# A change to a kernel

A Trainium2 kernel in raw Bass. Each change is traced through the code before it is run; then its result is given, and at the end why.

## The inputs

The reference program's inputs, by name, type and shape:

~~~text
L0_attn_x: float32 [1, 1024, 512]
L0_attn_wq_a: float32 [128, 512]
L0_attn_q_a_ln_w: float32 [128]
L0_attn_wq_b: float32 [4096, 128]
L0_attn_wkv_a: float32 [96, 512]
L0_attn_kv_a_ln_w: float32 [32]
L0_attn_wkv_b: float32 [6144, 32]
L0_attn_wo: float32 [512, 4096]
L0_ffn_gate_w: int32 [1376, 512]
L0_ffn_gate_s: float32 [1]
L0_ffn_up_w: int32 [1376, 512]
L0_ffn_up_s: float32 [1]
L0_ffn_down_w: int32 [512, 1376]
L0_ffn_down_s: float32 [1]
L0_c: float32 [1, 512]
L0_wmod: float32 [512, 3072]
~~~

## The kernel

This version passes the check below. Parts that the changes do not touch are left out, as marked.

~~~python
import concourse.bass as bass
from concourse import mybir
from concourse.alu_op_type import AluOpType as ALU
from contextlib import ExitStack
import math
import numpy as np
F32 = mybir.dt.float32
F32R = mybir.dt.float32r
BF16 = mybir.dt.bfloat16
I32 = mybir.dt.int32
ACT = mybir.ActivationFunctionType
AX = mybir.AxisListType
P = 128
S, D, H = 1024, 512, 32
R, L, HALF = 128, 32, 32
NOPE, VD = 64, 128
I = 1376
G, HG = 8, 4
KR = 2 * HALF + L
KD = D // P
NS = S // P
QB = 512
NQB = S // QB
NC, IT = I // P, I % P
NCH = NC + 1
EPS_RMS, EPS_LN = 1e-6, 1e-5
FLOOR = 0.25
MASKED = -1e30
STEPS = [(qb, kt) for qb in range(NQB) for kt in range((qb + 1) * QB // P)]
NSTEP = len(STEPS)
ADDS = [s for s in range(NSTEP) if STEPS[s][1] > 0]
NADD = len(ADDS)
ROWS = R + KR + 2 * HALF
KV = R + 2 * HALF
COLUMN_PARTS, ROW_PARTS = [1, 0, 4, 3], [2, 5]
def maxima_parts():
    parts = []
    for qt in range(NS):
        for lo in range(0, (qt + 1) * P, 512):
            w = min(512, (qt + 1) * P - lo)
            n = 512 // w
            parts += [(qt, lo, w, h, n) for h in range(0, HG, n)]
    return sorted(parts, key=lambda part: (part[0] >= NS // 2, part[3] + part[4]))
PARTS = maxima_parts()
HANDED = (1,)
def softmax_scale():
    m = 0.1 * math.log(128.0) + 1.0
    return (NOPE + 2 * HALF) ** -0.5 * m * m
def width(s):
    qb, kt = STEPS[s]
    return min(QB, (qb + 1) * QB - kt * P)
def units_of(s):
    return width(s) // P
def first_tile(s):
    return (STEPS[s][0] + 1) * QB // P - units_of(s)
EXPS = [(s, i, min(2, units_of(s) - i)) for s in range(NSTEP) for i in range(0, units_of(s), 2)]
NEXP = len(EXPS)
FIRST_EXP = [min(e for e in range(NEXP) if EXPS[e][0] == s) for s in range(NSTEP)]
LAST_EXP = [max(e for e in range(NEXP) if EXPS[e][0] == s) for s in range(NSTEP)]
DIAGONALS = [s for s in range(NSTEP) if first_tile(s) == STEPS[s][1]]
UNITS = [(s, i) for s in range(NSTEP) for i in range(units_of(s))]
NUNIT = len(UNITS)
VALUE_LAG, ADD_LAG = 3, 2
HELD = [s for s in range(NSTEP - 1) if units_of(s) == 2]
def due(n, lag, held=()):
    after = [s + 1 if s in held else s for s in range(NSTEP)]
    return [((n - lag) // NUNIT * -1, s) for s in range(NSTEP)
            if UNITS.index((after[s], units_of(after[s]) - 1)) == (n - lag) % NUNIT]
VALUES = [due(n, VALUE_LAG, HELD) for n in range(NUNIT)]
SUMS = [due(n, ADD_LAG) for n in range(NUNIT)]
LATE_VALUES = [s for n in range(NUNIT) for ago, s in VALUES[n] if ago]
LATE_SUMS = [s for n in range(NUNIT) for ago, s in SUMS[n] if ago]
def blocks_of(qb):
    return (qb + 1) * QB // P
# ... lines 75 to 84 left out
        self.lnq, self.bias = sem("lnq_scaled"), sem("projection_bias")
# ... lines 86 to 89 left out
        self.pj, self.ss, self.rt, self.inv = sem("projected"), sem("squares"), sem("rms_roots"), sem("rms_inverse")
        self.cr, self.kr, self.t2 = sem("latents_read"), sem("key_made"), sem("latents_turned")
        self.qh, self.ql = sem("latents_high"), sem("latents_low")
        self.wf, self.wh, self.wl = sem("w_folded"), sem("w_high"), sem("w_low")
        self.side, self.free = sem("side_filled"), [sem(f"side_bank{b}_free") for b in range(3)]
# ... lines 95 to 122 left out
        self.lnq = take("lnq", [P, 1])
# ... lines 124 to 153 left out
        self.inverse = take("inverse", [P, QB // L])
        self.RT = take("RT", [P, 4, 512])
        self.RE = take("RE", [P, 2, 512])
        self.WP = take("WP", [P, 2 * P])
# ... lines 158 to 160 left out
        self.WF = take("WF", [P, 3 * P])
# ... lines 162 to 181 left out
        self.key = take("key", [P, 2, KR])
# ... lines 183 to 231 left out
    def take(self, name, shape, dt=F32):
        size = 2 if dt == BF16 else 4
        for n in shape[1:]:
            size *= n
        offset = self.at
        self.at += (size + 31) // 32 * 32
        assert self.at <= 229344, name
        return self.nc.alloc_sbuf_tensor_at(name, shape, dt, offset=offset)
    def hidden_part(self, hl, b):
        whole = self.Q[:, b, hl].rearrange("p f h q -> p (f h q)")
        lo = whole.shape[1] // 2 if b == 0 else 0
        return whole[:, lo:lo + NCH * P].rearrange("p (c n) -> p c n", n=P)
    def key_parts(self, b):
        return self.key[:, b].rearrange("p (n c) -> p c n", c=3)
    def slot(self, s):
        qb, kt = STEPS[s]
        return self.SUM[qb] if kt == 0 else self.PR[:, ADDS.index(s) % 2]
    def out_of(self, g, qb):
        return self.attn[:, g, qb * QB:(qb + 1) * QB]
QUERY_PLACES = [(0.10, ("w", 0), 0.5), (0.105, ("w", 1), 0.15), (0.11, ("w", 2), 0.15), (0.26, ("even", 0), 1.2),
                (0.29, ("odd", 0), 1.2), (0.34, ("lat", 0), 1.3), (0.38, ("split", 0), 0.0),
                (0.47, ("even", 1), 1.2), (0.50, ("odd", 1), 1.2), (0.55, ("lat", 1), 1.3), (0.60, ("split", 1), 0.0)]
WINDOW_US = 57.0
SLACK = 0.04
def maxima_places(begin, end):
    cost = [0.14 + w * n / 960 for _, _, w, _, n in PARTS]
    places = [(begin + (end - begin) * sum(cost[:k]) / sum(cost), ("part", k), cost[k]) for k in range(len(PARTS))]
    return places + [(end + 0.02, ("join",), 0.1), (end + 0.07, ("rows",), 0.3)]
def group_places(g, places):
    return [(place, (name[0], g) + name[1:], 0.0 if name[0] in ("even", "odd") and g in HANDED else busy)
            for place, name, busy in places]
def window_table(w):
    places = []
    if w == G - 1:
        places += group_places(w, [(0.06 + 0.1 * m, ("fold", m), 1.3) for m in range(G)])
        places += group_places(w, [(0.3 + 0.3 * n, ("gate", n), 2.5) for n in range(2)])
        places += group_places(w, [(0.38 + 0.06 * (KD * n + d), ("mod", 2 + n, d), 0.6) for n in range(2) for d in range(KD)])
    else:
        places += group_places(w + 1, maxima_places(0.04, 0.78))
        if w < G - 2:
            places += group_places(w + 2, QUERY_PLACES)
    if w > 0:
        places += [(0.15, ("den", w - 1, 1), 0.7), (0.16, ("inv", w - 1, 1), 0.8), (0.24, ("norm", w - 1, 1), 0.0)]
    places += [(0.42, ("den", w, 0), 0.7), (0.43, ("inv", w, 0), 0.8), (0.50, ("norm", w, 0), 0.0)]
    places.sort(key=lambda x: x[0])
    table = []
    free = 0.0
    for n in range(NUNIT):
        place = (n + 1) / NUNIT
        for ago, s in SUMS[n]:
            if s in ADDS:
                free = max(free, place) + (HG * width(s) / 960 + 0.07) / WINDOW_US
        names = []
        while places and (n == NUNIT - 1 or max(places[0][0], free - SLACK) <= place):
            _, name, busy = places.pop(0)
            names.append(name)
            free = max(free, place) + busy / WINDOW_US
        table.append(names)
    return table
TABLES = [window_table(w) for w in range(G)]
FIRST_FOLDS = [("w", 0, i) for i in range(3)]
FIRST_QUERIES = [[(kind, 0, hf) for kind in ("even", "odd", "lat", "split")] for hf in range(2)]
INPUT_STEPS = {2: FIRST_FOLDS, NS - 3: FIRST_QUERIES[0][0:2], NS - 2: FIRST_QUERIES[0][2:4], NS - 1: [("modrow", 0, 0)]}
FIRST_MAXIMA = [("modrow", 0, 1)]
FIRST_MAXIMA += [key for _, key, _ in sorted(group_places(0, maxima_places(0.04, 0.84)) + group_places(1, QUERY_PLACES),
                                             key=lambda x: x[0])]
BANKED = ("w", "even", "odd", "lat", "part", "rows", "den", "fold", "modrow")
def side_turns():
    order = sum(INPUT_STEPS.values(), []) + FIRST_QUERIES[1] + FIRST_MAXIMA
    for w in range(G):
        for names in TABLES[w]:
            order += names
    order.append(("den", G - 1, 1))
    return {key: n for n, key in enumerate(key for key in order if key[0] in BANKED)}
TURN = side_turns()
DEN0 = {w: TURN[("den", w, 0)] for w in range(G)}
DEN1 = {w: TURN[("den", w, 1)] for w in range(G)}
def bank_of(turn):
    return 5 + turn % 3
def freed(key):
    return TURN[key] // 3 + 1
def sp_program(nc, t, out, M, S_):
    sp = nc.sync
    def wait_free(engine, key):
        engine.wait_ge(S_.free[TURN[key] % 3], freed(key))
    def load_columns(n):
        sp.dma_start(M.mod_c[n], t["wmod_c"][n]).then_inc(S_.wm[n], 16)
    def load_rows(n):
        sp.wait_ge(S_.mc, n + 1)
        sp.dma_start(M.mod_r[n], t["wmod_r"][n]).then_inc(S_.wm[4 + n], 16)
    def load_weights(g):
        if g > 0:
            sp.wait_ge(S_.wl, g)
        sp.dma_start(M.WP[:], t["wq_pe"][g]).then_inc(S_.w, 16)
        sp.dma_start(M.WN[:].rearrange("p h r -> p (h r)"), t["wq_nope"][g]).then_inc(S_.w, 16)
        sp.dma_start(M.WK[:].rearrange("p h r -> p (h r)"), t["wk"][g]).then_inc(S_.w, 16)
    def send_queries(g, hf):
        cols = slice(hf * QB, hf * QB + QB)
        sp.wait_ge(S_.tl, 2 * g + hf + 1)
        if g > 1:
            sp.wait_ge(S_.sc, NEXP * (g - 2) + (FIRST_EXP[4] if hf == 0 else NEXP))
        for h in range(HG):
            sp.dma_start(M.Q[0:KR, g % 2, :, hf, h, :].bitcast(F32),
                         M.TQ[h * L:(h + 1) * L, :, :, cols].bitcast(F32)).then_inc(S_.q[hf][h], 16)
    def send_maxima(g):
        wait_free(sp, ("rows", g))
        sp.dma_start(M.Q[KR:KR + 1, g % 2, 0].rearrange("p f h (n q) -> p (f h n) q", q=P).bitcast(F32),
                     M.NM[:].bitcast(F32)).then_inc(S_.nd, 16)
    def load_wo(m):
        if m >= 2:
            sp.wait_ge(S_.side, TURN[("fold", G - 1, m - 2)] + 1)
        sp.dma_start(M.WO[m % 2], t["wo"][m].rearrange("p (h d) -> p h d", h=HG)).then_inc(S_.wo[m % 2], 16)
    def load_chunk(ch):
        b, m = ch % 2, P if ch < NC else IT
        for k, name in ((0, "gate_w"), (1, "up_w")):
            sp.dma_start(M.WI[:, b, k, :, 0:m], t[name][:, :, ch * P:ch * P + m]).then_inc(S_.fw[b], 16)
        sp.dma_start(M.DI[0:m, b, :], t["down_w"][ch * P:ch * P + m, :]).then_inc(S_.fw[b], 16)
# ... lines 349 to 406 left out
def pe_program(nc, M, PS, S_):
    pe = nc.tensor
    def mod_rows(n, dst):
        pe.wait_ge(S_.wm[4 + n], 16)
        pe.wait_ge(S_.scb, 1)
        for k in range(KD):
            ins = pe.matmul(dst, M.scb[:, k, :], M.mod_r[n][:, k, :], start=(k == 0), stop=(k == KD - 1))
        return ins
    def shift_projected():
        pe.wait_ge(S_.wa, 16)
        pe.wait_ge(S_.mc, 2)
        for k in range(KD):
            ins = pe.matmul(PS[0:1, 5, 0:ROWS], M.mod_col[:, 1, k:k + 1], M.WA[:, k, :], start=(k == 0), stop=(k == KD - 1))
        ins.then_inc(S_.m, 1)
    def turn_inputs(st):
        b = st % 2
        pe.wait_ge(S_.xn, st + 1)
        if st >= 2:
            pe.wait_ge(S_.lo, st - 1)
        for d in range(KD):
            ins = pe.transpose(PS[:, b, d * P:(d + 1) * P], M.x[:, st, d * P:(d + 1) * P], M.ident[:])
        ins.then_inc(S_.tr, 1)
    def project_inputs(st):
# ... lines 430 to 435 left out
        for n, (h, w) in enumerate(((M.hH[:, st], M.WAH), (M.hL[st], M.WAH), (M.hH[:, st], M.WAL))):
            if n == 2:
                pe.wait_ge(S_.wal, 1)
            for k in range(KD):
                pe.matmul(PS[:, 2 + b, 0:ROWS], h[:, k, :], w[:, k, :], start=(n == 0 and k == 0), stop=False)
        pe.wait_ge(S_.one, 2)
        pe.wait_ge(S_.bias, 2)
        for hl in range(2):
            ins = pe.matmul(PS[:, 2 + b, 0:ROWS], M.oner[:], M.bias[:, hl, :], start=False, stop=hl == 1)
        ins.then_inc(S_.pj, 1)
    def turn_latents(st):
        b = st % 2
        half = PS[:, 4, :]
        pe.wait_ge(S_.kr, st + 1)
        if st >= 1:
            pe.wait_ge(S_.ql, st)
        pe.transpose(half[:, 0:P], M.qn[:, b, :], M.ident[:])
        pe.transpose(half[0:KR, P:2 * P], M.key[:, b, :], M.ident[:]).then_inc(S_.t2, 1)
    def side_bank(turn):
        if turn >= 3:
            pe.wait_ge(S_.free[turn % 3], turn // 3)
        return PS[:, bank_of(turn), :]
    def fold_nope(g, i):
        bank = side_bank(TURN[("w", g, i)])
        pe.wait_ge(S_.w, 48 * (g + 1))
        for h in ((0, 1), (2,), (3,))[i]:
            ins = pe.matmul(bank[:, h * L:(h + 1) * L], M.WN[:, h, :], M.WK[:, h, :], start=True, stop=True)
        ins.then_inc(S_.side, 1)
    def project_queries(kind, g, hf):
        block = ("even", "odd", "lat").index(kind)
        cols = slice(hf * 512, hf * 512 + 512)
        bank = side_bank(TURN[(kind, g, hf)])
        pe.wait_ge(S_.wl, g + 1)
        if g == 0:
            pe.wait_ge(S_.ql, NS // 2 * (hf + 1))
        for k, (w, q) in enumerate(((M.WH, M.QNH), (M.WL, M.QNH), (M.WH, M.QNL))):
            ins = pe.matmul(bank, w[:, block * P:(block + 1) * P], q[:, cols], start=(k == 0), stop=(k == 2))
        ins.then_inc(S_.side, 1)
    def maxima_part(g, k):
        qt, lo, w, h0, n = PARTS[k]
        bank = side_bank(TURN[("part", g, k)])
        diagonal = (qt + 1) * P == lo + w
        qs = slice(qt % 4 * P, qt % 4 * P + P)
        for i in range(n):
            pe.wait_ge(S_.q[qt // 4][h0 + i], 16 * (g + 1))
            ins = pe.matmul(bank[:, i * w:(i + 1) * w], M.Q[0:KR, g % 2, 0, qt // 4, h0 + i, qs],
                            M.KH[0:KR, lo:lo + w], start=(i == 0), stop=(i == n - 1 and not diagonal))
        if diagonal:
            corner = bank[:, 0:n * w].rearrange("p (h k) -> p h k", k=w)[:, :, w - P:]
            ins = pe.matmul(corner, M.identb[:], M.maskb[:].unsqueeze(1).broadcast_to([P, n, P]), start=False, stop=True)
        ins.then_inc(S_.side, 1)
    def maxima_rows(g):
        bank = side_bank(TURN[("rows", g)])
        pe.wait_ge(S_.nm, g + 1)
        pe.transpose(bank[0:HG * NS, 0:P], M.NMa[:].rearrange("p f h n -> p (f h n)"), M.ident[:]).then_inc(S_.side, 1)
    def denominator(w, qb):
        bank = side_bank((DEN0, DEN1)[qb][w])
        pe.wait_ge(S_.ad, NADD * w + (3 if qb == 0 else NADD))
        for h in range(HG):
            ins = pe.matmul(bank[h * L:(h + 1) * L, :], M.ones[:], M.SUM[qb][:, h, :], start=True, stop=True)
        ins.then_inc(S_.side, 1)
    def fold_values(m):
        bank = side_bank(TURN[("fold", G - 1, m)])
        pe.wait_ge(S_.wv, 16)
        pe.wait_ge(S_.wo[m % 2], 16 * (m // 2 + 1))
        for h in range(HG):
            ins = pe.matmul(bank[h * L:(h + 1) * L, :], M.WV[:, m, h, :], M.WO[m % 2][:, h, :], start=True, stop=True)
        ins.then_inc(S_.side, 1)
    def side(key):
        kind, g = key[0:2]
        if kind == "w":
            fold_nope(g, key[2])
        elif kind in ("even", "odd", "lat"):
            project_queries(kind, g, key[2])
        elif kind == "part":
            maxima_part(g, key[2])
        elif kind == "rows":
            maxima_rows(g)
        elif kind == "den":
            denominator(g, key[2])
        elif kind == "modrow":
            mod_rows(key[2], side_bank(TURN[key])).then_inc(S_.side, 1)
        elif kind == "fold":
            fold_values(key[2])
    def keep_busy(times):
        for _ in range(times):
            pe.matmul(PS[:, 3, :], M.maskb[:], M.identb[:].unsqueeze(1).broadcast_to([P, HG, P]), start=True, stop=True)
    def scores(w, s, i):
        qb, kt = STEPS[s]
        e = FIRST_EXP[s] + i // 2
        turn = NEXP * w + e
        if i % 2 == 0 and turn >= 2:
            pe.wait_ge(S_.p, turn - 1)
        if s == 0 and i == 0:
            pe.wait_ge(S_.nd, 16 * (w + 1))
        ks = slice(kt * P, (kt + 1) * P)
        q0 = (first_tile(s) + i) * P - qb * QB
        qs = slice(q0, q0 + P)
        dst = PS[:, 2 * (turn % 2) + i % 2, :]
        diagonal = i == 0 and s in DIAGONALS
        pe.matmul(dst, M.KH[0:KR + 1, ks], M.Q[0:KR + 1, w % 2, 0, qb, :, qs], start=True, stop=False)
        pe.matmul(dst, M.KL[0:KR, ks], M.Q[0:KR, w % 2, 0, qb, :, qs], start=False, stop=False)
# ... lines 538 to 542 left out
    def values(w, s):
        qb, kt = STEPS[s]
        wd = width(s)
        pe.wait_ge(S_.p, NEXP * w + LAST_EXP[s] + 1)
        if kt == 0 and 2 * w + qb > 0:
            pe.wait_ge(S_.o, 2 * w + qb)
        for h in range(HG):
            ins = pe.matmul(PS[h * L:(h + 1) * L, 4, QB - wd:QB], M.V[:, kt, :], M.slot(s)[:, h, 0:wd],
                            start=(kt == 0), stop=(kt == blocks_of(qb) - 1))
        ins.then_inc(S_.pv, 1)
# ... lines 553 to 563 left out
        for key in INPUT_STEPS.get(st, ()):
            side(key)
    for key in FIRST_QUERIES[1]:
# ... lines 567 to 570 left out
    for key in FIRST_MAXIMA:
# ... lines 572 to 588 left out
    def products(st):
        b = st % 2
        pe.wait_ge(S_.al, st + 1)
        if st >= 2:
            pe.wait_ge(S_.yr, st - 1)
        for n, (a, w) in enumerate(((M.AH, M.MH), (M.AL, M.MH), (M.AH, M.ML))):
            for g in range(G):
                ins = pe.matmul(PS[:, b, :], a[:, b, g, :], w[:, g, :], start=(n == 0 and g == 0), stop=(n == 2 and g == G - 1))
        ins.then_inc(S_.y, 1)
    def turn_hidden(st):
        b = st % 2
        pe.wait_ge(S_.xn2, st + 1)
        if st >= 2:
            pe.wait_ge(S_.full2, st - 1)
        for d in range(KD):
            ins = pe.transpose(PS[:, 2 + b, d * P:(d + 1) * P], M.xn2[:, b, d * P:(d + 1) * P], M.ident[:])
        ins.then_inc(S_.tr2, 1)
    for b in range(3):
        pe.wait_ge(S_.free[b], (len(TURN) + 2 - b) // 3)
    for st in range(NS):
        products(st)
# ... lines 610 to 628 left out
    def down(st):
        b = st % 2
        if st >= 2:
            pe.wait_ge(S_.yr2, st - 1)
        for rest, chunks in ((0, range(NC)), (1, (NC,))):
            pe.wait_ge(S_.hl, 2 * st + 1 + rest)
            k = IT if rest else P
            for n, (a, w) in enumerate(((M.HH, M.DH), (M.HL, M.DH), (M.HH, M.DL))):
                for ch in chunks:
                    ins = pe.matmul(PS[:, b, :], a[b][0:k, ch, :], w[0:k, ch, :],
                                    start=(n == 0 and ch == 0), stop=(n == 2 and rest == 1))
        ins.then_inc(S_.y2, 1)
# ... lines 641 to 646 left out
def act_program(nc, t, M, PS, S_):
# ... lines 648 to 653 left out
    def root(st):
        act.wait_ge(S_.mv, 2 * st + 2)
        act.activation(M.rstd[:, st:st + 1], M.mv[:, st, 1:2], ACT.Sqrt, bias=M.eps[:, 1:2]).then_inc(S_.sq, 1)
    def weights_modulated():
        act.wait_ge(S_.wa, 16)
        act.wait_ge(S_.mc, 1)
        for k in range(KD):
            ins = act.activation(M.WAH[:, k, :], M.WA[:, k, :], ACT.Copy, scale=M.mod_col[:, 0, k:k + 1])
        ins.then_inc(S_.wah, 1)
    def normalise_input(st):
        act.wait_ge(S_.rs, 2 * st + 2)
        act.activation(M.x[:, st, :], M.x[:, st, :], ACT.Identity, scale=M.rstd[:, st:st + 1],
                       bias=M.shift[:, st:st + 1]).then_inc(S_.xn, 1)
    def h_high(st):
        act.wait_ge(S_.tr, st + 1)
        act.activation(M.hH[:, st].rearrange("p k n -> p (k n)"), PS[:, st % 2, :], ACT.Copy).then_inc(S_.hi, 1)
    def roots(st):
        b = st % 2
        bank = PS[:, 2 + b, :]
        act.wait_ge(S_.pj, st + 1)
        if st >= 2:
            act.wait_ge(S_.cr, st - 1)
        act.activation(M.squares[:, b, 0:R], bank[:, 0:R], ACT.Square, scale=R ** -0.5,
                       accum_out=M.ms[:, b, 0:1]).then_inc(S_.ss, 1)
        act.activation(M.squares[:, b, R:], bank[:, KV:KV + L], ACT.Square, scale=L ** -0.5,
                       accum_out=M.ms[:, b, 1:2]).then_inc(S_.ss, 1)
        act.wait_ge(S_.ss, 2 * st + 2)
        act.activation(M.rms[:, b, :], M.ms[:, b, :], ACT.Sqrt, bias=M.eps[:, 0:1]).then_inc(S_.rt, 1)
    def latents_high(st):
        b = st % 2
        cols = slice(st * P, (st + 1) * P)
        half = PS[:, 4, :]
        act.wait_ge(S_.t2, st + 1)
        act.activation(M.QNH[:, cols], half[:, 0:P], ACT.Copy)
        act.activation(M.KH[0:KR, cols], half[0:KR, P:2 * P], ACT.Copy).then_inc(S_.qh, 1)
    def weights_high(g):
        act.wait_ge(S_.wf, g + 1)
        for i in range(3):
            act.wait_ge(S_.free[TURN[("w", g, i)] % 3], freed(("w", g, i)))
        act.activation(M.WH[:], M.WF[:], ACT.Copy).then_inc(S_.wh, 1)
    def queries_copied(kind, g, hf):
        turn = TURN[(kind, g, hf)]
        act.wait_ge(S_.side, turn + 1)
        act.wait_ge(S_.re, 2 * (2 * g + hf))
        act.activation(M.RT[:, ("even", "odd").index(kind), :], PS[:, bank_of(turn), :], ACT.Copy).then_inc(
            S_.free[turn % 3], 1)
    def latent_high(g, hf):
        turn = TURN[("lat", g, hf)]
        cols = slice(hf * 512, hf * 512 + 512)
        for h in range(HG):
            act.wait_ge(S_.q[hf][h], 16 * g)
        act.wait_ge(S_.side, turn + 1)
        act.activation(M.TQ[:, 2, 0, cols], PS[:, bank_of(turn), :], ACT.Copy).then_inc(S_.lh, 1)
    def split_high(g, hf):
        cols = slice(hf * 512, hf * 512 + 512)
        if g > 0:
            for h in range(HG):
                act.wait_ge(S_.q[hf][h], 16 * g)
        act.wait_ge(S_.re, 2 * (2 * g + hf) + 2)
        act.activation(M.TQ[:, 0:2, 0, cols], M.RE[:], ACT.Copy).then_inc(S_.th, 1)
    def side(key):
        if key[0] == "w" and key[2] == 2:
            weights_high(key[1])
        elif key[0] in ("even", "odd") and key[1] in HANDED:
            queries_copied(key[0], key[1], key[2])
        elif key[0] == "lat" and key[1] in HANDED:
            latent_high(key[1], key[2])
        elif key[0] == "split":
            split_high(key[1], key[2])
    def exponentials(w, e):
        s, i, n = EXPS[e]
        qb, kt = STEPS[s]
        turn = NEXP * w + e
        act.wait_ge(S_.sc, turn + 1)
        if i == 0 and kt == 0:
            if w > 0:
                act.wait_ge(S_.side, (DEN0, DEN1)[qb][w - 1] + 1)
# ... lines 731 to 739 left out
    def empty(w, qb):
        act.wait_ge(S_.pv, NSTEP * w + (4 if qb == 0 else NSTEP))
        act.activation(M.out_of(w, qb), PS[:, 4, :], ACT.Copy).then_inc(S_.o, 1)
# ... lines 743 to 761 left out
        for key in INPUT_STEPS.get(st, ()):
            side(key)
    for key in FIRST_QUERIES[1] + FIRST_MAXIMA:
# ... lines 765 to 776 left out
    def attn_high(st):
        act.wait_ge(S_.no, 2 * (G - 1) + st * P // QB + 1)
        if st >= 2:
            act.wait_ge(S_.y, st - 1)
        act.activation(M.AH[:, st % 2], M.attn[:, :, st * P:(st + 1) * P], ACT.Copy).then_inc(S_.ah, 1)
    def root2(st):
        b = st % 2
        act.wait_ge(S_.mv2, 2 * st + 2)
        act.activation(M.rstd[:, b:b + 1], M.mv[:, b, 1:2], ACT.Sqrt, bias=M.eps[:, 1:2]).then_inc(S_.sq2, 1)
    def modulate2(st):
        b = st % 2
        act.wait_ge(S_.tr2, st + 1)
        if st >= 2:
            act.wait_ge(S_.lo2, st - 1)
        for d in range(KD):
            ins = act.activation(M.full2[:, b, d, :], PS[:, 2 + b, d * P:(d + 1) * P], ACT.Identity,
                                 scale=M.mod_col[:, 2, d:d + 1], bias=M.mod_col[:, 3, d:d + 1])
        ins.then_inc(S_.full2, 1)
# ... lines 795 to 804 left out
    def chunk_high(ch):
        b, m = ch % 2, P if ch < NC else IT
        act.wait_ge(S_.fw[b], 48 * (ch // 2 + 1))
        if ch >= 2:
            act.wait_ge(S_.fu, ch - 1)
        act.activation(M.FH[:, b, :, :, 0:m], M.WI[:, b, :, :, 0:m], ACT.Copy).then_inc(S_.fh, 1)
    def down_high(ch):
        m = P if ch < NC else IT
        act.activation(M.DH[0:m, ch, :], M.DI[0:m, ch % 2, :], ACT.Copy).then_inc(S_.fdh, 1)
    def silu_gate(ch):
        b, m = ch % 2, P if ch < NC else IT
        act.wait_ge(S_.fg, ch + 1)
        if ch >= 1:
            act.wait_ge(S_.fhid, ch)
        act.activation(M.SG[0:m, :].rearrange("p (b n) -> p b n", b=2), PS[0:m, 4 * b:4 * b + 2, :], ACT.Silu,
                       scale=M.ffn_s[0:m, 0:1]).then_inc(S_.fsg, 1)
    def hidden_high(st, rest):
        b = st % 2
        if not rest:
            if st >= 2:
                act.wait_ge(S_.y2, st - 1)
            act.activation(M.HH[b][:, 0:NC, :], M.wide[:, :, st * P:(st + 1) * P], ACT.Copy).then_inc(S_.hh, 1)
        else:
            act.activation(M.HH[b][0:IT, NC, :], M.hid_rest[0:IT, st * P:(st + 1) * P], ACT.Copy).then_inc(S_.hh, 1)
# ... lines 829 to 851 left out
def dve_program(nc, M, PS, S_):
    dve = nc.vector
    def moments(st):
        dve.wait_ge(S_.x[st], 16)
        dve.bn_stats(M.stats[:, st, :], M.x[:, st, :]).then_inc(S_.mv, 1)
        dve.wait_ge(S_.mv, 2 * st + 1)
        dve.bn_aggr(M.mv[:, st, :], M.stats[:, st, :]).then_inc(S_.mv, 1)
    def inverse_root(st):
        dve.wait_ge(S_.sq, st + 1)
        dve.reciprocal(M.rstd[:, st:st + 1], M.rstd[:, st:st + 1]).then_inc(S_.rs, 1)
        dve.wait_ge(S_.rs, 2 * st + 1)
        dve.tensor_scalar(M.shift[:, st:st + 1], M.mv[:, st, 0:1], M.rstd[:, st:st + 1], -1.0, ALU.mult,
                          ALU.mult).then_inc(S_.rs, 1)
    def mod_column(n, d):
        return dve.tensor_tensor_reduce(out=M.mod_c[n][:, d, :], in0=M.mod_c[n][:, d, :], in1=M.c_rows[:], scale=1.0,
                                        scalar=1.0 if n % 2 == 0 else 0.0, op0=ALU.mult, op1=ALU.add,
                                        accum_out=M.mod_col[:, n, d:d + 1])
    def mod_first(n):
        dve.wait_ge(S_.silur, 1)
        dve.wait_ge(S_.wm[n], 16)
        for d in range(KD):
            ins = mod_column(n, d)
        ins.then_inc(S_.mc, 1)
    def mod_late(n, d):
        dve.wait_ge(S_.wm[n], 16)
        mod_column(n, d).then_inc(S_.mc, 1)
    def weights_rest():
        dve.wait_ge(S_.wah, 1)
        for k in range(KD):
            ins = dve.scalar_tensor_tensor(out=M.WAL[:, k, :], in0=M.WA[:, k, :], scalar=M.mod_col[:, 0, k:k + 1],
                                           in1=M.WAH[:, k, :].bitcast(F32), op0=ALU.mult, op1=ALU.subtract)
        ins.then_inc(S_.wal, 1)
    def shift_split():
        dve.wait_ge(S_.m, 1)
        dve.tensor_copy(M.bias[:, 0, :], PS[0:1, 5, 0:ROWS]).then_inc(S_.bias, 1)
        dve.wait_ge(S_.bias, 1)
        dve.tensor_tensor(M.bias[:, 1, :], PS[0:1, 5, 0:ROWS], M.bias[:, 0, :].bitcast(F32), ALU.subtract).then_inc(S_.bias, 1)
    def h_low(st):
        dve.wait_ge(S_.hi, st + 1)
        dve.tensor_tensor(M.hL[st].rearrange("p k n -> p (k n)"), PS[:, st % 2, :],
                          M.hH[:, st].rearrange("p k n -> p (k n)").bitcast(F32), ALU.subtract).then_inc(S_.lo, 1)
    def scale(st):
        b = st % 2
        bank = PS[:, 2 + b, :]
        dve.wait_ge(S_.rt, st + 1)
        dve.reciprocal(M.rms[:, b, :], M.rms[:, b, :]).then_inc(S_.inv, 1)
        if st >= 2:
            dve.wait_ge(S_.t2, st - 1)
            dve.wait_ge(S_.kr, st - 1)
        dve.tensor_tensor(M.rot[:, b, 0, :], bank[:, R:KV], M.rope_k[:, st, 0, :], ALU.mult)
        dve.tensor_tensor(M.rot[:, b, 1, :], bank[:, KV + L:ROWS], M.rope_k[:, st, 1, :], ALU.mult)
        dve.wait_ge(S_.inv, st + 1)
        dve.tensor_scalar(M.qn[:, b, :], bank[:, 0:R], M.rms[:, b, 0:1], None, ALU.mult)
        dve.scalar_tensor_tensor(out=M.key_parts(b)[:, 2], in0=bank[:, KV:KV + L], scalar=M.rms[:, b, 1:2],
                                 in1=M.lnkv[:], op0=ALU.mult, op1=ALU.mult).then_inc(S_.cr, 1)
    def latents_low(st):
        b = st % 2
        cols = slice(st * P, (st + 1) * P)
        half = PS[:, 4, :]
        dve.wait_ge(S_.qh, st + 1)
        dve.tensor_tensor(M.QNL[:, cols], half[:, 0:P], M.QNH[:, cols].bitcast(F32), ALU.subtract)
        dve.tensor_tensor(M.KL[0:KR, cols], half[0:KR, P:2 * P], M.KH[0:KR, cols].bitcast(F32),
                          ALU.subtract).then_inc(S_.ql, 1)
    def weights_folded(g, i):
        turn = TURN[("w", g, i)]
        h0, h1 = ((0, 2), (2, 3), (3, 4))[i]
        if i == 0:
            dve.wait_ge(S_.w, 48 * (g + 1))
            if g == 0:
                dve.wait_ge(S_.lnq, 1)
            if g > 0:
                dve.wait_ge(S_.wl, g)
            dve.tensor_scalar(M.WF[:, 0:2 * P], M.WP[:], M.lnq[:], None, ALU.mult).then_inc(S_.wf, 1)
        dve.wait_ge(S_.side, turn + 1)
        dve.tensor_scalar(M.WF[:, 2 * P + h0 * L:2 * P + h1 * L], PS[:, bank_of(turn), h0 * L:h1 * L], M.lnq[:], None,
                          ALU.mult).then_inc(S_.free[turn % 3], 1)
    def even(g, hf):
        turn = TURN[("even", g, hf)]
        cols = slice(hf * 512, hf * 512 + 512)
        half = 2 * g + hf
        dve.wait_ge(S_.side, turn + 1)
        if half > 0:
            dve.wait_ge(S_.re, 2 * half)
        dve.tensor_tensor(M.RT[:, 0, :], PS[:, bank_of(turn), :], M.cos[:, cols], ALU.mult)
        dve.tensor_tensor(M.RT[:, 3, :], PS[:, bank_of(turn), :], M.sin[:, cols], ALU.mult).then_inc(S_.free[turn % 3], 1)
    def odd(g, hf):
        turn = TURN[("odd", g, hf)]
        cols = slice(hf * 512, hf * 512 + 512)
        dve.wait_ge(S_.side, turn + 1)
        dve.tensor_tensor(M.RT[:, 1, :], PS[:, bank_of(turn), :], M.sin[:, cols], ALU.mult)
        dve.tensor_tensor(M.RT[:, 2, :], PS[:, bank_of(turn), :], M.cos[:, cols], ALU.mult).then_inc(S_.free[turn % 3], 1)
        if (g, hf) == (0, 1):
            for kind in ("even", "odd"):
                dve.wait_ge(S_.free[TURN[(kind, g, hf)] % 3], freed((kind, g, hf)))
            dve.wait_ge(S_.tl, 1)
            dve.tensor_tensor(M.RE[:, 0, :], M.RT[:, 0, :], M.RT[:, 1, :], ALU.subtract).then_inc(S_.re, 1)
            dve.tensor_tensor(M.RE[:, 1, :], M.RT[:, 2, :], M.RT[:, 3, :], ALU.add).then_inc(S_.re, 1)
    def latent(g, hf):
        turn = TURN[("lat", g, hf)]
        cols = slice(hf * 512, hf * 512 + 512)
        if g not in HANDED:
            if g > 0:
                for h in range(HG):
                    dve.wait_ge(S_.q[hf][h], 16 * g)
            dve.wait_ge(S_.side, turn + 1)
            dve.tensor_copy(M.TQ[:, 2, 0, cols], PS[:, bank_of(turn), :]).then_inc(S_.lh, 1)
        dve.wait_ge(S_.lh, 2 * g + hf + 1)
        dve.tensor_tensor(M.TQ[:, 2, 1, cols], PS[:, bank_of(turn), :], M.TQ[:, 2, 0, cols].bitcast(F32),
                          ALU.subtract).then_inc(S_.free[turn % 3], 1)
    def split_low_first(hf):
        cols = slice(hf * 512, hf * 512 + 512)
        dve.wait_ge(S_.free[TURN[("lat", 0, hf)] % 3], freed(("lat", 0, hf)))
        dve.wait_ge(S_.th, hf + 1)
        dve.tensor_tensor(M.TQ[:, 0:2, 1, cols], M.RE[:], M.TQ[:, 0:2, 0, cols].bitcast(F32),
                          ALU.subtract).then_inc(S_.tl, 1)
    def part_reduced(g, k):
        qt, lo, w, h0, n = PARTS[k]
        turn = TURN[("part", g, k)]
        dst = M.NMb[:, h0:h0 + n, qt % 4] if lo > 0 else M.NMa[:, qt // 4, h0:h0 + n, qt % 4]
        dve.wait_ge(S_.side, turn + 1)
        dve.tensor_reduce(dst, PS[:, bank_of(turn), 0:n * w].rearrange("p (h k) -> p h k", k=w), axis=AX.X, op=ALU.max,
                          negate=True).then_inc(S_.free[turn % 3], 1)
    def join(g):
        for k in (len(PARTS) - 3, len(PARTS) - 2, len(PARTS) - 1):
            dve.wait_ge(S_.free[TURN[("part", g, k)] % 3], freed(("part", g, k)))
        dve.tensor_tensor(M.NMa[:, 1], M.NMa[:, 1], M.NMb[:], ALU.min).then_inc(S_.nm, 1)
    def rows_copied(g):
        turn = TURN[("rows", g)]
        dve.wait_ge(S_.side, turn + 1)
        if g > 0:
            dve.wait_ge(S_.nd, 16 * g)
        dve.tensor_copy(M.NM[:], PS[0:HG * NS, bank_of(turn), 0:P]).then_inc(S_.free[turn % 3], 1)
    def gate_copied(key):
        turn = TURN[key]
        dve.wait_ge(S_.side, turn + 1)
        dve.tensor_copy((M.gate_a, M.gate_b)[key[2]][:], PS[:, bank_of(turn), :]).then_inc(S_.free[turn % 3], 1)
    def sums_copied(w, qb):
        turn = (DEN0, DEN1)[qb][w]
        dve.wait_ge(S_.side, turn + 1)
        if 2 * w + qb > 0:
            dve.wait_ge(S_.no, 2 * w + qb)
        dve.transpose(M.RD[:], PS[:, bank_of(turn), :]).then_inc(S_.free[turn % 3], 1)
    def invert(w, qb):
        half = 2 * w + qb
        dve.wait_ge(S_.free[(DEN0, DEN1)[qb][w] % 3], freed(("den", w, qb)))
        dve.reciprocal(M.inverse[:], M.RD[:].rearrange("p (n l) -> p n l", l=L)[:, :, 0]).then_inc(S_.rd, 1)
        dve.wait_ge(S_.rd, 2 * half + 1)
        dve.transpose(M.RD[:].rearrange("p (n l) -> p n l", l=L),
                      M.inverse[:].unsqueeze(2).broadcast_to([P, QB // L, L])).then_inc(S_.rd, 1)
    def fold_copied(m):
        turn = TURN[("fold", G - 1, m)]
        dve.wait_ge(S_.side, turn + 1)
        if m == 0:
            dve.wait_ge(S_.sc, NEXP * (G - 1))
        dve.tensor_copy(M.MH[:, m, :], PS[:, bank_of(turn), :]).then_inc(S_.mh, 1)
        dve.wait_ge(S_.mh, m + 1)
        dve.tensor_tensor(M.ML[:, m, :], PS[:, bank_of(turn), :], M.MH[:, m, :].bitcast(F32),
                          ALU.subtract).then_inc(S_.free[turn % 3], 1)
    def floor_gate(n):
        gate = (M.gate_a, M.gate_b)[n]
        size, twice = M.floor[:, 0, :], M.floor[:, 1, :]
        dve.scalar_tensor_tensor(out=size, in0=gate[:], scalar=-1.0, in1=gate[:], op0=ALU.mult, op1=ALU.max).then_inc(S_.gt, 1)
        dve.tensor_scalar(twice, gate[:], 0.0, 2.0, ALU.is_ge, ALU.mult).then_inc(S_.gt, 1)
        dve.wait_ge(S_.gt, 4 * n + 2)
        dve.tensor_scalar(size, size, FLOOR, None, ALU.max).then_inc(S_.gt, 1)
        dve.wait_ge(S_.gt, 4 * n + 3)
        dve.scalar_tensor_tensor(out=gate[:], in0=twice, scalar=-1.0, in1=size, op0=ALU.add, op1=ALU.mult).then_inc(S_.gt, 1)
        dve.wait_ge(S_.gt, 4 * n + 4)
    def side(key):
        kind, g = key[0:2]
        if kind == "w":
            weights_folded(g, key[2])
        elif kind == "even" and g not in HANDED:
            even(g, key[2])
        elif kind == "odd" and g not in HANDED:
            odd(g, key[2])
        elif kind == "lat":
            latent(g, key[2])
        elif kind == "split" and (g, key[2]) == (0, 1):
            split_low_first(key[2])
        elif kind == "part":
            part_reduced(g, key[2])
        elif kind == "join":
            join(g)
        elif kind == "rows":
            rows_copied(g)
        elif kind == "mod":
            mod_late(key[2], key[3])
        elif kind == "modrow":
            gate_copied(key)
        elif kind == "den":
            sums_copied(g, key[2])
        elif kind == "inv":
            invert(g, key[2])
        elif kind == "fold":
            fold_copied(key[2])
        elif kind == "gate":
            floor_gate(key[2])
    def add(w, s):
        qb, kt = STEPS[s]
        wd = width(s)
        j = ADDS.index(s)
        dve.wait_ge(S_.p, NEXP * w + LAST_EXP[s] + 1)
        if kt == 1:
            dve.wait_ge(S_.pv, NSTEP * w + s)
        if NADD * w + j > 0:
            dve.wait_ge(S_.ad, NADD * w + j)
        sums = M.SUM[qb][:, :, QB - wd:QB]
        dve.tensor_tensor(sums, sums, M.slot(s)[:, :, 0:wd], ALU.add).then_inc(S_.ad, 1)
# ... lines 1061 to 1078 left out
    for st in range(NS + 1):
# ... lines 1080 to 1092 left out
        if st == 1:
            dve.tensor_scalar(M.lnq[:], M.lnq[:], softmax_scale(), None, ALU.mult).then_inc(S_.lnq, 1)
        if st == NS - 3:
            dve.wait_ge(S_.tables, 32)
        for key in INPUT_STEPS.get(st, ()):
            side(key)
    for key in FIRST_QUERIES[1] + FIRST_MAXIMA:
# ... lines 1100 to 1109 left out
    def attn_low(st):
        dve.wait_ge(S_.ah, st + 1)
        dve.tensor_tensor(M.AL[:, st % 2], M.attn[:, :, st * P:(st + 1) * P], M.AH[:, st % 2].bitcast(F32),
                          ALU.subtract).then_inc(S_.al, 1)
    def gated(st):
        b = st % 2
        dve.wait_ge(S_.y, st + 1)
        if st >= 2:
            dve.wait_ge(S_.yg, st - 1)
        dve.tensor_tensor(M.Y[:, b], PS[:, b, :], M.gate_a[:], ALU.mult).then_inc(S_.yr, 1)
    def normalise2(st):
        b = st % 2
# ... lines 1122 to 1130 left out
        dve.tensor_scalar(M.xn2[:, b, :], M.x1[:, st, :], M.mv[:, b, 0:1], M.rstd[:, b:b + 1],
                          ALU.subtract, ALU.mult).then_inc(S_.xn2, 1)
    def h2_high(st):
        dve.wait_ge(S_.full2, st + 1)
        dve.tensor_copy(M.h2H[:, :, st * P:(st + 1) * P], M.full2[:, st % 2]).then_inc(S_.hi2, 1)
# ... lines 1136 to 1146 left out
    def chunk_low(ch):
        b, m = ch % 2, P if ch < NC else IT
        dve.wait_ge(S_.fh, ch + 1)
        dve.tensor_tensor(M.FL[:, b, :, :, 0:m], M.WI[:, b, :, :, 0:m], M.FH[:, b, :, :, 0:m].bitcast(F32),
                          ALU.subtract).then_inc(S_.fl, 1)
    def down_low(ch):
        m = P if ch < NC else IT
        dve.wait_ge(S_.fdh, ch + 1)
        dve.tensor_tensor(M.DL[0:m, ch, :], M.DI[0:m, ch % 2, :], M.DH[0:m, ch, :].bitcast(F32),
                          ALU.subtract).then_inc(S_.fdl, 1)
    def hidden(ch):
        b, m = ch % 2, P if ch < NC else IT
        dve.wait_ge(S_.fsg, ch + 1)
        dve.wait_ge(S_.fu, ch + 1)
        dve.scalar_tensor_tensor(
            out=M.wide[:, ch, :] if ch < NC else M.hid_rest[0:m, :],
            in0=PS[0:m, 4 * b + 2:4 * b + 4, :].rearrange("p b n -> p (b n)"), scalar=M.ffn_s[0:m, 1:2],
            in1=M.SG[0:m, :], op0=ALU.mult, op1=ALU.mult).then_inc(S_.fhid, 1)
    def hidden_low(st, rest):
        b = st % 2
        dve.wait_ge(S_.hh, 2 * st + 1 + rest)
        if not rest:
            dve.tensor_tensor(M.HL[b][:, 0:NC, :], M.wide[:, :, st * P:(st + 1) * P], M.HH[b][:, 0:NC, :].bitcast(F32),
                              ALU.subtract).then_inc(S_.hl, 1)
        else:
            dve.tensor_tensor(M.HL[b][0:IT, NC, :], M.hid_rest[0:IT, st * P:(st + 1) * P],
                              M.HH[b][0:IT, NC, :].bitcast(F32), ALU.subtract).then_inc(S_.hl, 1)
    def gated2(st):
        b = st % 2
        dve.wait_ge(S_.y2, st + 1)
        if st >= 2:
            dve.wait_ge(S_.ot, st - 1)
        dve.scalar_tensor_tensor(out=M.Y2[:, b], in0=PS[:, b, :], scalar=M.ffn_s[:, 2:3], in1=M.gate_b[:],
                                 op0=ALU.mult, op1=ALU.mult).then_inc(S_.yr2, 1)
    chunk_low(0)
    normalise2(NS - 1)
# ... lines 1183 to 1199 left out
def pool_program(nc, M, S_):
# ... lines 1201 to 1221 left out
    def keys(st):
        b = st % 2
        rot = M.rot[:, b].rearrange("p r (c n) -> p r c n", c=2)
        pool.wait_ge(S_.cr, st + 1)
        pool.tensor_copy(M.V[:, st, :], M.key_parts(b)[:, 2])
        pool.tensor_tensor(M.key_parts(b)[:, 0:2], rot[:, 0], rot[:, 1], ALU.add).then_inc(S_.kr, 1)
    def weights_low(g):
        pool.wait_ge(S_.wh, g + 1)
        pool.tensor_tensor(M.WL[:], M.WF[:], M.WH[:].bitcast(F32), ALU.subtract).then_inc(S_.wl, 1)
    def rotate(g, hf):
        half = 2 * g + hf
        for kind in ("even", "odd"):
            pool.wait_ge(S_.free[TURN[(kind, g, hf)] % 3], freed((kind, g, hf)))
        pool.wait_ge(S_.tl, half)
        pool.tensor_tensor(M.RE[:, 0, :], M.RT[:, 0, :], M.RT[:, 1, :], ALU.subtract).then_inc(S_.re, 1)
        pool.tensor_tensor(M.RE[:, 1, :], M.RT[:, 2, :], M.RT[:, 3, :], ALU.add).then_inc(S_.re, 1)
    def rotate_even(g, hf):
        cols = slice(hf * 512, hf * 512 + 512)
        half = 2 * (g - 1) + hf
        pool.wait_ge(S_.free[TURN[("even", g, hf)] % 3], freed(("even", g, hf)))
        pool.tensor_tensor(M.RT[:, 3, :], M.RT[:, 0, :], M.sin[:, cols], ALU.mult).then_inc(S_.rp, 1)
        pool.wait_ge(S_.rp, 4 * half + 1)
        pool.tensor_tensor(M.RT[:, 0, :], M.RT[:, 0, :], M.cos[:, cols], ALU.mult).then_inc(S_.rp, 1)
    def rotate_odd(g, hf):
        cols = slice(hf * 512, hf * 512 + 512)
        half = 2 * (g - 1) + hf
        pool.wait_ge(S_.free[TURN[("odd", g, hf)] % 3], freed(("odd", g, hf)))
        pool.tensor_tensor(M.RT[:, 2, :], M.RT[:, 1, :], M.cos[:, cols], ALU.mult).then_inc(S_.rp, 1)
        pool.wait_ge(S_.rp, 4 * half + 3)
        pool.tensor_tensor(M.RT[:, 1, :], M.RT[:, 1, :], M.sin[:, cols], ALU.mult).then_inc(S_.rp, 1)
        pool.wait_ge(S_.rp, 4 * half + 4)
        pool.wait_ge(S_.tl, 2 * g + hf)
        pool.tensor_tensor(M.RE[:, 0, :], M.RT[:, 0, :], M.RT[:, 1, :], ALU.subtract).then_inc(S_.re, 1)
        pool.tensor_tensor(M.RE[:, 1, :], M.RT[:, 2, :], M.RT[:, 3, :], ALU.add).then_inc(S_.re, 1)
    def split_low(g, hf):
        cols = slice(hf * 512, hf * 512 + 512)
        pool.wait_ge(S_.free[TURN[("lat", g, hf)] % 3], freed(("lat", g, hf)))
        pool.wait_ge(S_.th, 2 * g + hf + 1)
        pool.tensor_tensor(M.TQ[:, 0:2, 1, cols], M.RE[:], M.TQ[:, 0:2, 0, cols].bitcast(F32),
                           ALU.subtract).then_inc(S_.tl, 1)
    def normalise(w, qb):
        pool.wait_ge(S_.o, 2 * w + qb + 1)
        pool.wait_ge(S_.rd, 2 * (2 * w + qb + 1))
        pool.tensor_tensor(M.out_of(w, qb), M.out_of(w, qb), M.RD[:], ALU.mult).then_inc(S_.no, 1)
    def side(key):
        kind, g = key[0:2]
        if kind == "w" and key[2] == 2:
            weights_low(g)
        elif kind == "even" and g in HANDED:
            rotate_even(g, key[2])
        elif kind == "odd" and g in HANDED:
            rotate_odd(g, key[2])
        elif kind == "odd" and (g, key[2]) != (0, 1):
            rotate(g, key[2])
        elif kind == "split" and (g, key[2]) != (0, 1):
            split_low(g, key[2])
        elif kind == "norm":
            normalise(g, key[2])
    for st in range(NS + 1):
        if st < NS:
            keys(st)
        if st == NS - 3:
            pool.wait_ge(S_.tables, 32)
        for key in INPUT_STEPS.get(st, ()):
            side(key)
    for key in FIRST_QUERIES[1] + FIRST_MAXIMA:
        side(key)
    for w in range(G):
        for n in range(NUNIT):
            for name in TABLES[w][n]:
                side(name)
# ... lines 1293 to 1312 left out
def build(nc, t, out):
    with ExitStack() as top:
        S_ = Signals(lambda name: top.enter_context(nc.semaphore(name)))
        PS = top.enter_context(nc.psum_tensor("PS", [P, 8, 512], F32))
        M = Memory(nc)
        sp_program(nc, t, out, M, S_)
        act_program(nc, t, M, PS, S_)
        pool_program(nc, M, S_)
        dve_program(nc, M, PS, S_)
        pe_program(nc, M, PS, S_)
        nc.all_engine_barrier()
def rotary_tables():
    dim, base, factor, orig = 2 * HALF, 10000.0, 128.0, 1024
    def corr(r):
        return dim * math.log(orig / (r * 2 * math.pi)) / (2 * math.log(base))
    low, high = max(math.floor(corr(32.0)), 0), min(math.ceil(corr(1.0)), dim - 1)
    hi = high + 0.001 if low == high else float(high)
    ramp = np.clip((np.arange(dim // 2, dtype=np.float32) - low) / (hi - low), 0.0, 1.0)
    keep = 1.0 - ramp
    extra = 1.0 / base ** (np.arange(0, dim, 2, dtype=np.float32) / dim)
    inv = extra / factor * (1.0 - keep) + extra * keep
    freqs = np.outer(np.arange(S, dtype=np.float32), inv)
    return np.cos(freqs).astype(np.float32), np.sin(freqs).astype(np.float32)
def kernel(**inputs):
# ... lines 1337 to 1346 left out
    t = {
        "x": a["L0_attn_x"][0],
        "c": a["L0_c"].reshape(KD, P).T,
        "c_rows": np.tile(a["L0_c"], (P, 1)),
# ... lines 1351 to 1354 left out
        "lnkv": np.tile(a["L0_attn_kv_a_ln_w"], (P, 1)),
        "ffn_s": np.tile(np.concatenate([a["L0_ffn_gate_s"], a["L0_ffn_up_s"], a["L0_ffn_down_s"]]), (P, 1)),
        "cos": np.tile(cosT, (4, 1)),
        "sin": np.tile(sinT, (4, 1)),
# ... lines 1359 to 1371 left out
    for name, v in t.items():
        v = np.ascontiguousarray(v)
        arrays["in_" + name] = v
        aps[name] = nc.dram_tensor("in_" + name, v.shape, mybir.dt.from_np(v.dtype), kind="ExternalInput").ap()
    out = nc.dram_tensor("out_0", (S, D), F32, kind="ExternalOutput").ap()
# ... lines 1377 to 1380 left out
~~~

## The check

Each version is built for the chip and then run in the instruction-level simulator with its race detector on. The run must end, and the outputs must be finite and agree with the reference within bounds. A version can fail by a data race, a semaphore race, a deadlock, NaN or inf, wrong values, a read of memory that it has not written, or a refusal by the build. The simulator fills memory that was never written with NaN and refuses most reads of bytes that still belong to an earlier tile. The race detector takes semaphore waits and drains, with what follows from them, as order. Queue order serves between TensorE's matmuls and transposes, except in the row-tile case below; on another engine it does not order a compute instruction's write after an earlier compute instruction's read, whatever the distance. It also counts as data races, when nothing orders them, two engines on one PSUM bank and 32-partition quadrant, reads included; two matmuls from different row tiles of one tiling mode into one bank and quadrant; and two Pool instructions in which different Q7 cores both read or both write the same 16 partitions, the cores being counted from each operand's start partition. A wait on an engine's compute instruction covers its earlier compute instructions. Most reads of SBUF or PSUM bytes last written under another tensor's name are refused, padding included.

## Change 1, to the kernel above

~~~diff
--- before.py
+++ after.py
@@ -248,7 +248,7 @@
         return self.SUM[qb] if kt == 0 else self.PR[:, ADDS.index(s) % 2]
     def out_of(self, g, qb):
         return self.attn[:, g, qb * QB:(qb + 1) * QB]
-QUERY_PLACES = [(0.10, ("w", 0), 0.5), (0.105, ("w", 1), 0.15), (0.11, ("w", 2), 0.15), (0.26, ("even", 0), 1.2),
+QUERY_PLACES = [(0.10, ("w",), 0.8), (0.26, ("even", 0), 1.2),
                 (0.29, ("odd", 0), 1.2), (0.34, ("lat", 0), 1.3), (0.38, ("split", 0), 0.0),
                 (0.47, ("even", 1), 1.2), (0.50, ("odd", 1), 1.2), (0.55, ("lat", 1), 1.3), (0.60, ("split", 1), 0.0)]
 WINDOW_US = 57.0
@@ -287,9 +287,13 @@
             names.append(name)
             free = max(free, place) + busy / WINDOW_US
         table.append(names)
+    for n in range(NUNIT):
+        for name in [x for x in table[n] if x[0] == "den"]:
+            table[n].remove(name)
+            table[min(m for m in range(n, NUNIT) if VALUES[m])].insert(0, name)
     return table
 TABLES = [window_table(w) for w in range(G)]
-FIRST_FOLDS = [("w", 0, i) for i in range(3)]
+FIRST_FOLDS = [("w", 0)]
 FIRST_QUERIES = [[(kind, 0, hf) for kind in ("even", "odd", "lat", "split")] for hf in range(2)]
 INPUT_STEPS = {2: FIRST_FOLDS, NS - 3: FIRST_QUERIES[0][0:2], NS - 2: FIRST_QUERIES[0][2:4], NS - 1: [("modrow", 0, 0)]}
 FIRST_MAXIMA = [("modrow", 0, 1)]
@@ -455,10 +459,10 @@
         if turn >= 3:
             pe.wait_ge(S_.free[turn % 3], turn // 3)
         return PS[:, bank_of(turn), :]
-    def fold_nope(g, i):
-        bank = side_bank(TURN[("w", g, i)])
+    def fold_nope(g):
+        bank = side_bank(TURN[("w", g)])
         pe.wait_ge(S_.w, 48 * (g + 1))
-        for h in ((0, 1), (2,), (3,))[i]:
+        for h in range(HG):
             ins = pe.matmul(bank[:, h * L:(h + 1) * L], M.WN[:, h, :], M.WK[:, h, :], start=True, stop=True)
         ins.then_inc(S_.side, 1)
     def project_queries(kind, g, hf):
@@ -504,7 +508,7 @@
     def side(key):
         kind, g = key[0:2]
         if kind == "w":
-            fold_nope(g, key[2])
+            fold_nope(g)
         elif kind in ("even", "odd", "lat"):
             project_queries(kind, g, key[2])
         elif kind == "part":
@@ -688,8 +692,7 @@
         act.activation(M.KH[0:KR, cols], half[0:KR, P:2 * P], ACT.Copy).then_inc(S_.qh, 1)
     def weights_high(g):
         act.wait_ge(S_.wf, g + 1)
-        for i in range(3):
-            act.wait_ge(S_.free[TURN[("w", g, i)] % 3], freed(("w", g, i)))
+        act.wait_ge(S_.free[TURN[("w", g)] % 3], freed(("w", g)))
         act.activation(M.WH[:], M.WF[:], ACT.Copy).then_inc(S_.wh, 1)
     def queries_copied(kind, g, hf):
         turn = TURN[(kind, g, hf)]
@@ -712,7 +715,7 @@
         act.wait_ge(S_.re, 2 * (2 * g + hf) + 2)
         act.activation(M.TQ[:, 0:2, 0, cols], M.RE[:], ACT.Copy).then_inc(S_.th, 1)
     def side(key):
-        if key[0] == "w" and key[2] == 2:
+        if key[0] == "w":
             weights_high(key[1])
         elif key[0] in ("even", "odd") and key[1] in HANDED:
             queries_copied(key[0], key[1], key[2])
@@ -912,19 +915,17 @@
         dve.tensor_tensor(M.QNL[:, cols], half[:, 0:P], M.QNH[:, cols].bitcast(F32), ALU.subtract)
         dve.tensor_tensor(M.KL[0:KR, cols], half[0:KR, P:2 * P], M.KH[0:KR, cols].bitcast(F32),
                           ALU.subtract).then_inc(S_.ql, 1)
-    def weights_folded(g, i):
-        turn = TURN[("w", g, i)]
-        h0, h1 = ((0, 2), (2, 3), (3, 4))[i]
-        if i == 0:
-            dve.wait_ge(S_.w, 48 * (g + 1))
-            if g == 0:
-                dve.wait_ge(S_.lnq, 1)
-            if g > 0:
-                dve.wait_ge(S_.wl, g)
-            dve.tensor_scalar(M.WF[:, 0:2 * P], M.WP[:], M.lnq[:], None, ALU.mult).then_inc(S_.wf, 1)
+    def weights_folded(g):
+        turn = TURN[("w", g)]
+        dve.wait_ge(S_.w, 48 * (g + 1))
+        if g == 0:
+            dve.wait_ge(S_.lnq, 1)
+        if g > 0:
+            dve.wait_ge(S_.wl, g)
+        dve.tensor_scalar(M.WF[:, 0:2 * P], M.WP[:], M.lnq[:], None, ALU.mult).then_inc(S_.wf, 1)
         dve.wait_ge(S_.side, turn + 1)
-        dve.tensor_scalar(M.WF[:, 2 * P + h0 * L:2 * P + h1 * L], PS[:, bank_of(turn), h0 * L:h1 * L], M.lnq[:], None,
-                          ALU.mult).then_inc(S_.free[turn % 3], 1)
+        dve.tensor_scalar(M.WF[:, 2 * P:3 * P], PS[:, bank_of(turn), 0:P], M.lnq[:], None, ALU.mult).then_inc(
+            S_.free[turn % 3], 1)
     def even(g, hf):
         turn = TURN[("even", g, hf)]
         cols = slice(hf * 512, hf * 512 + 512)
@@ -1020,7 +1021,7 @@
     def side(key):
         kind, g = key[0:2]
         if kind == "w":
-            weights_folded(g, key[2])
+            weights_folded(g)
         elif kind == "even" and g not in HANDED:
             even(g, key[2])
         elif kind == "odd" and g not in HANDED:
@@ -1265,7 +1266,7 @@
         pool.tensor_tensor(M.out_of(w, qb), M.out_of(w, qb), M.RD[:], ALU.mult).then_inc(S_.no, 1)
     def side(key):
         kind, g = key[0:2]
-        if kind == "w" and key[2] == 2:
+        if kind == "w":
             weights_low(g)
         elif kind == "even" and g in HANDED:
             rotate_even(g, key[2])
~~~

### Trace

1. The diff, hunk by hunk.
- QUERY_PLACES: three entries ("w", i) become one ("w",) at 0.10 with busy 0.8.
- window_table: after the table is filled, each "den" moves to the front of the first unit m >= n with VALUES[m] non-empty. "inv" and "norm" are not touched.
- FIRST_FOLDS: one key ("w", 0). TURN, banks 5 to 7 and the free[] counts are all renumbered.
- PE fold_nope: four matmuls into one bank, one increment of side. PE side follows.
- ACT weights_high: one wait on free. ACT side fires on every "w".
- DVE weights_folded: WF[0:2P], then WF[2P:3P] from columns 0:128 of the bank, one increment of free. DVE side follows.
- Pool side: weights_low on every "w".

2. The merged fold. Do keys agree? group_places builds (name[0], g) + name[1:], so ("w",) gives ("w", g), and FIRST_FOLDS gives ("w", 0). Both match `TURN[("w", g)]`. Each fold has one side increment and one free increment. wf, wh and wl each rise once per g, as before.

3. Four matmuls with start=True into one bank: does one clear harm another? The columns are disjoint and each group is a single matmul, so nothing is accumulated afterwards. The Trainium skill's PSUM page says that the clear touches bits and not data. The DVE reads after `wait_ge(S_.side, turn + 1)`, whose increment sits on the last matmul, and matmuls complete in program order. Closed.

4. WF. The first DVE write waits for wl >= g, which follows Pool's read of WF and WH. ACT waits for wf and for `freed(("w", g))`, which the second WF write increments. Waiting on that later write covers the earlier one. `load_weights` waits on wl, which is downstream of both reads. Closed.

5. Renumbered turns. Turn 0 is still the first fold in bank 5, where shift_projected wrote, so that neighbour keeps its position. even(0,0), odd(0,0) and lat(0,0) take turns 1, 2 and 3. Turn 3 waits for free[0] >= 1, which the DVE gives after the fold. `(len(TURN) + 2 - b) // 3` adapts to the new length. join names the last three parts by key. Closed.

6. The moved dens. STEPS has 12 steps with units 4,3,2,1,4,4,4,4,4,3,2,1, so NUNIT = 36. Last units are 3,6,8,9,13,17,21,25,29,32,34,35. HELD = [2, 10]. With lag 3, VALUES is non-empty at n = 2, 6, 9, 12, 16, 20, 24, 28, 32, 35. Any n up to 35 has a target, so min() never sees an empty sequence. Question: can "den" pass its own "inv", which stays where it was placed?

7. Window 0, den(0,0) at 0.42 and inv at 0.43. PARTS has 38 entries with total cost 24.52, so a 512-wide part steps the place by 0.0203 and costs 0.0118 of the window; a 384-wide one steps 0.0163 and costs 0.0095. Running the loop with the adds of s=1, 2, 3 at n=8, 10, 11:
- n=12: free ends at 0.409 after odd and one part.
- n=13: 0.443 after a part and lat.
- n=14: 0.467 after two parts.
- n=15 (place 0.4444): split, two parts, free 0.490; den needs 0.450 <= 0.4444, refused.
- n=16 (0.4722): den enters, free 0.503; a part at 0.426 brings free to 0.5145; inv needs 0.4745 <= 0.4722, refused.
So den is at 16, where VALUES[16] is non-empty, and inv comes at 17. Den stays ahead of inv. Window 0 is in order.

8. Window 1: den(0,1) at 0.15, inv(0,1) at 0.16. Places of the first parts: 0.040, 0.0563, 0.0766, 0.0969, 0.1132, 0.1336, 0.1499, 0.1702.
- n=0 (0.0278): the add of s=10 gives free 0.0477; no name.
- n=1 (0.0556): the add of s=11 gives 0.0661; part 0 gives 0.0756.
- n=2 (0.0833): parts 1, 2; free 0.107.
- n=3 (0.1111): part 3, then w at 0.8/57 = 0.0140; free 0.135.
- n=4 (0.1389): parts 4, 5; free 0.160.
- n=5 (0.1667): SUMS[5] is s=0, kt=0, not in ADDS. Part 6 gives free 0.1785; den needs max(0.15, 0.1385) <= 0.1667, enters, free 0.1908; inv needs max(0.16, 0.1508) <= 0.1667, enters.
Both are in table[5], with a margin of 0.007 on the place and 0.016 on free. VALUES[5] is empty, so den moves to the front of table[6]. inv stays in table[5].

9. What does the DVE do with that? `invert(0, 1)` begins with `dve.wait_ge(S_.free[(DEN0, DEN1)[qb][w] % 3], freed(("den", w, qb)))`, a count of TURN//3 + 1 on that bank. The increment that reaches it is at the end of `sums_copied(0, 1)`, a DVE instruction that is now in unit 6, behind the wait on the same queue.

10. Can another increment meet that count? Earlier turns on the bank give at most TURN//3. A later turn on the bank cannot be filled, because `side_bank` on PE waits for free >= turn // 3, which needs the den's own release. ACT frees banks only for g = 1 in queries_copied, and those keys lie in FIRST_MAXIMA. So no other increment can serve.

11. Does the DVE walk the table in that order? Its window loop is partly in left-out lines (1100 to 1109), which are not guessed at. The printed Pool loop runs `for name in TABLES[w][n]: side(name)`, side_turns numbers turns by the same order, and DVE's side() dispatches "den" and "inv" as separate keys. Nothing in the diff moves inv behind den or makes the DVE take den first. On the printed lines inv is issued first.

12. Consequences elsewhere. Pool's normalise(0,1) waits for rd >= 4, which never comes. PE may issue den(0,1), but its bank is never released and PE stops at a later turn. ACT then runs out of scores. All engines end up waiting. In windows 2 to 5 the same names have the same early places, so the inversion repeats there.

13. Weighing. The merged fold is sound: keys, counts and orders close. The table edit separates den(0,1) from inv(0,1) at units 6 and 5 of window 1, and the in-order DVE queue then waits on its own later instruction, whatever the schedule. No race or wrong value was found before that point. The forecast is a deadlock in window 1; the remaining doubt is the unseen DVE loop.

Verdict before the run: it deadlocks (chance of passing: 5 in 100).

### Result

The version deadlocked.

~~~text
DeadlockException: Deadlock detected!
simulate(): machine quiescent with 8 timeline(s) still parked — deadlock:
  Core 0: DVE waits for an instruction of its own.
  Core 0: DVE is stuck at I-2164 (Reciprocal, kernel.py:998): side_bank2_free (Sem158) is 36 and must be >= 37. DVE I-2169 (StreamTranspose, kernel.py:994) would add 1, but comes 3 instructions after this wait, on the same engine; 94 more instructions would add to it.
  Core 0: ACT is stuck at I-647 (EventSemaphore, just before kernel.py:742): scores (Sem175) is 24 and must be >= 25. PE I-4502 (Matmult, kernel.py:542) would add 1, but comes 5 instructions after I-4497, where PE is stuck; 135 more instructions would add to it.
  Core 0: PE is stuck at I-4497 (EventSemaphore, just before kernel.py:485): side_bank2_free (Sem158) is 36 and must be >= 37. DVE I-2169 (StreamTranspose, kernel.py:994) would add 1, but comes 3 instructions after I-2164, where DVE is stuck; 94 more instructions would add to it.
  Core 0: SP is stuck at I-197 (EventSemaphore, just before kernel.py:338): rot_low (Sem163) is 6 and must be >= 7. PL I-1479 (TensorTensor, kernel.py:1261) would add 1, but comes 5 instructions after I-1471, where PL is stuck; 9 more instructions would add to it.
  Core 0: PL is stuck at I-1471 (TensorTensor, kernel.py:1266): sums_inverted (Sem180) is 2 and must be >= 4. DVE I-2164 (Reciprocal, kernel.py:998) would add 1, but DVE is stuck at it; 29 more instructions would add to it.
~~~

## Trying a fix

Steps 8 and 9 found this. `Reciprocal` I-2164 is `invert(0, 1)`, stuck with `side_bank2_free` at 36 of 37; `StreamTranspose` I-2169, its own `sums_copied(0, 1)`, comes 3 instructions later on DVE. The repair must move "inv", and any overtaken "norm", with its "den".

~~~diff
--- before.py
+++ after.py
@@ -290,6 +290,10 @@
     for n in range(NUNIT):
         for name in [x for x in table[n] if x[0] == "den"]:
-            table[n].remove(name)
-            table[min(m for m in range(n, NUNIT) if VALUES[m])].insert(0, name)
+            m = min(k for k in range(n, NUNIT) if VALUES[k])
+            chain = [name] + [x for k in range(n, m) for x in table[k]
+                              if x[0] in ("inv", "norm") and x[1:] == name[1:]]
+            for k in range(n, m):
+                table[k] = [x for x in table[k] if x not in chain]
+            table[m] = chain + [x for x in table[m] if x not in chain]
     return table
 TABLES = [window_table(w) for w in range(G)]
~~~

In every window "den" now precedes its "inv", and "inv" its "norm", because the names overtaken by the move go with it in their old order. Each key still occurs once, so `TURN` and all counts stay whole. In window 1 both stand at unit 6, before "norm" at 0.24 and before step 4 needs `SUM[1]`. What remains is a second fault behind the deadlock, in the renumbered banks or in left-out lines; that risk looks small. Chance of passing: 85 in 100.

The patched version passed the check.

The pass confirms the pairing: "den" and "inv" move together, so this cures the fault and keeps both the merged fold and the move. In window 1 the inverse gives up one unit, from 5 to 6. The branch for an overtaken "norm" was not tested alone, and its need is not proven. Pairing the names while `places` is walked would be another place to mend. The patched version was not run on a chip.

## Why change 1 failed

The rule comes from the code and the message: an in-order engine cannot pass a wait that only its own later instruction meets. In the earlier kernel nothing moved "den" after the sort of `places`, so its lower place kept it ahead of its "inv". A chip would hang too, since the Trainium skill's page "PSUM — Partial Sum Buffer" calls the VectorE queue strict FIFO; that was not run.

The trace in hindsight. The forecast was right, and by the real cause. Steps 8 and 9 decided it and hold: at place 0.1667 both names enter unit 5, and the move takes the den alone. Step 7 also holds for window 0. Step 11 rested on left-out lines for the DVE's window loop; the message settles that doubt, as it shows the inverse issued ahead of the den's transpose. Step 12's count of 4 in `normalise` and PE's stop at a later turn are confirmed. Its claim that windows 2 to 5 repeat the inversion was not reached by the failing run. The patched version passed with the merged fold in place, which bears out steps 2 to 5.

To carry over. When a schedule-table edit moves one kind of entry to a later slot, check every entry that waits for it on the same in-order engine, and recompute the slots window by window, since window 0 can be in order while window 1 is not.
